# A change to a kernel

A Trainium2 kernel in Tile for eight cores. Each change is traced through the code before it is run; then its result is given, and at the end why.

## The inputs

From the reference program:

~~~python
kernel_name = 'mk_audio_tower_d1_tok_audfeat256_r4_a5d4a3'
~~~

The reference program's inputs, by name, type and shape, before any split over the cores:

~~~text
x: bfloat16 [64, 750, 64]
L0_tok_A_log: bfloat16 [3, 64, 64]
L0_tok_D: bfloat16 [3, 64]
L0_tok_W_dbc: bfloat16 [3, 129, 64]
L0_tok_W_dt: bfloat16 [3, 64, 1]
L0_tok_b_dt: bfloat16 [3, 64]
L0_attn_W1: bfloat16 [128, 64]
L0_attn_b1: bfloat16 [128]
L0_attn_W_ih: bfloat16 [192, 128]
L0_attn_b_ih: bfloat16 [192]
L0_attn_W_hh: bfloat16 [192, 64]
L0_attn_b_hh: bfloat16 [192]
L0_ffn_router_w: bfloat16 [8, 64]
L0_ffn_w1: bfloat16 [8, 64, 64]
L0_ffn_b1: bfloat16 [8, 64]
L0_ffn_w2: bfloat16 [8, 64, 64]
L0_ffn_b2: bfloat16 [8, 64]
~~~

## The kernel

This version passes the check below. Parts that the changes do not touch are left out, as marked.

~~~python
import heapq
from contextlib import ExitStack
import concourse.bass as bass
import concourse.tile as tile
from concourse import mybir
AF = mybir.ActivationFunctionType
ALU = mybir.AluOpType
AX = mybir.AxisListType
BF = mybir.dt.bfloat16
F32 = mybir.dt.float32
I32 = mybir.dt.int32
PSUM = bass.MemoryType.PSUM
NB = 8
STEPS = 187
CH = 11
NCH = STEPS // CH
KF = 8
JF = KF // 2
TS = [CH * 4, CH * 2, CH]
GROUPS = [(0, 7), (7, 15), (15, 17)]
LNG = [(0, 1), (1, 2), (2, 3)] + [(c, c + 2) for c in range(3, 17, 2)]
HR = 6
SCUT = [8, 4, 2]
CCUT = [2, 2, 1]
SESS = [(3, 7, 13), (7, 17, 40)]
EG = 1
NS0 = 3
PT = NB * CH
NDIR = 1
DEAD = 30.0
LC1 = 0.9400
LC2 = -0.2500
def input_shard_spec():
    return {"x": (("core_a", "core_b", "hbm"), None, None)}
def bc(ap, axis, n):
    a = ap.unsqueeze(axis)
    shape = list(a.shape)
    shape[axis] = n
    return a.broadcast_to(shape)
class Rec:
    SETS = {"E": {"exp", "tanh"}, "G": {"gelu", "tanh"}, "P": {"softplus"}}
    HOME = {"exp": "E", "tanh": "E", "gelu": "G", "softplus": "P"}
    def __init__(self, banks):
        self.ops, self.lw, self.rd, self.banks = [], {}, {}, banks
    def op(self, eng, occ, tail, fn, r=(), w=(), prio=0, acq=0, rel=0, tbl=None):
        i = len(self.ops)
        deps = set()
        for k in r:
            if k in self.lw:
                deps.add(self.lw[k])
            self.rd.setdefault(k, []).append(i)
        for k in w:
            if k in self.lw:
                deps.add(self.lw[k])
            deps.update(self.rd.get(k, ()))
            self.lw[k] = i
            self.rd[k] = []
        deps.discard(i)
        self.ops.append([eng, occ, tail, fn, deps, prio, acq, rel, tbl])
        return i
    def dve(self, n, fn, mode=1, ptr=0, **k):
        return self.op("DVE", (66 + n / mode) / 0.96 + 60 * ptr, 130, fn, **k)
    def scan(self, n, fn, **k):
        return self.op("DVE", (47 + 2 * n) / 0.96, 125, fn, **k)
    def act(self, n, fn, psum=False, ptr=0, **k):
        return self.op("ACT", (51 if psum else 93) + 0.833 * n + 93 * ptr, 152, fn, **k)
    def pool(self, n, fn, **k):
        return self.op("POOL", 142 + 1.887 * n, 150, fn, **k)
    def pe(self, n, fn, **k):
        return self.op("PE", 70 + 0.835 * n, 195, fn, **k)
    def dma(self, fn, lat=1900, **k):
        return self.op("SP", 400, lat, fn, **k)
    def schedule(self, slack=100, swpen=40, swslack=1200):
        ops = self.ops
        n = len(ops)
        left = [len(o[4]) for o in ops]
        users = [[] for _ in range(n)]
        for i, o in enumerate(ops):
            for d in o[4]:
                users[d].append(i)
        ready = [0.0] * n
        cand = {e: [] for e in ("PE", "ACT", "DVE", "POOL", "SP", "EXT")}
        free = {e: 0.0 for e in cand}
        start = [None] * n
        for i in range(n):
            if left[i] == 0:
                cand[ops[i][0]].append(i)
        banks = self.banks
        rel_ev = []
        tset = None
        done = 0
        ev = [(0.0, e) for e in cand]
        heapq.heapify(ev)
        seen = set()
        est = {}
        urg = {e: [i for i in range(n) if ops[i][0] == e and ops[i][5] <= -500] for e in cand}
        upos = {e: 0 for e in cand}
        def propagate(i, t):
            front = [i]
            est[i] = t
            for _ in range(8):
                nf = []
                for a in front:
                    f = est[a] + ops[a][1] + ops[a][2]
                    for u in users[a]:
                        if ops[u][5] <= -500 and start[u] is None and f > est.get(u, 0):
                            est[u] = f
                            nf.append(u)
                front = nf
        while done < n:
            if not ev:
                raise RuntimeError("stuck at %s: %s" % (t, [(i, ops[i][0], ops[i][5], [d for d in ops[i][4] if start[d] is None][:4]) for i in range(n) if start[i] is None and ops[i][5] > -400][:40]))
            t, _ = heapq.heappop(ev)
            if (t, 0) in seen:
                continue
            seen.add((t, 0))
            while rel_ev and rel_ev[0] <= t:
                heapq.heappop(rel_ev)
                banks += 1
            progress = True
            while progress:
                progress = False
                for e in cand:
                    if free[e] > t:
                        continue
                    best, bk = None, None
                    nxt, urgent = None, None
                    while upos[e] < len(urg[e]) and start[urg[e][upos[e]]] is not None:
                        upos[e] += 1
                    for i in urg[e][upos[e]:upos[e] + 3]:
                        x = est.get(i, -1)
                        if x > t and (urgent is None or x < urgent):
                            urgent = x
                    for i in cand[e]:
                        o = ops[i]
                        if ready[i] > t:
                            if nxt is None or ready[i] < nxt:
                                nxt = ready[i]
                            continue
                        if o[6] and banks < o[6]:
                            continue
                        key = o[5]
                        if o[8] and tset is not None and o[8] not in self.SETS[tset]:
                            key += swpen
                        if best is None or (key, i) < bk:
                            best, bk = i, (key, i)
                    if best is None:
                        if nxt is not None:
                            heapq.heappush(ev, (nxt, e))
                        continue
                    o = ops[best]
                    occ = o[1]
                    if e == "ACT" and o[8] and (tset is None or o[8] not in self.SETS[tset]):
                        occ += 1283
                    sw = e == "ACT" and o[8] and (tset is None or o[8] not in self.SETS[tset])
                    if urgent is not None and o[5] > -500 and t + occ > urgent + (swslack if sw else slack):
                        fit = None
                        for i in cand[e]:
                            q = ops[i]
                            if ready[i] <= t and not (q[6] and banks < q[6]) and t + q[1] <= urgent + slack and not (
                                    q[8] and tset is not None and q[8] not in self.SETS[tset]):
                                if fit is None or (q[5], i) < (ops[fit][5], fit):
                                    fit = i
                        if fit is None:
                            heapq.heappush(ev, (min(urgent, nxt) if nxt is not None else urgent, e))
                            continue
                        best = fit
# ... lines 168 to 185 left out
                    for u in users[best]:
                        lat = fin
                        ready[u] = max(ready[u], lat)
                        left[u] -= 1
                        if left[u] == 0:
# ... lines 191 to 193 left out
        order = sorted(range(n), key=lambda i: (start[i], i))
        return order
class Hold:
    def __init__(self):
        self.t = None
def record_all(X, part="main"):
    R = Rec(banks=6)
    def step_sizes(l, xt, bank):
        n = NB * TS[l]
        xf = xt[0:64].rearrange("p a b -> p (a b)")
        for i in range(n // PT):
            X.PE.matmul(bank[0:PT, n + i:n + i + 1], lhsT=xf[:, i * PT:(i + 1) * PT], rhs=X.w0b[0:64, l:l + 1], start=True, stop=True)
    def x0(c):
        p = c * 10 if c < NS0 else [z for a, b, z in SESS if a <= c < b][0]
        hd, hz = Hold(), Hold()
        direct = c < NS0
        def mm():
            hd.t = X.ps.tile([128, NB, 44], F32, name="ps")
            for b in range(0, NB, 2):
                X.PE.matmul(hd.t[:, b:b + 2].rearrange("p a b -> p (a b)"), lhsT=X.xtok(c, b // 2), rhs=X.idn[0:88, 0:88], start=True, stop=True)
        R.pe(500, mm, r=[("x", min(c, 1))], w=[("xps", c)], prio=p, acq=1)
        R.dve(352, lambda: X.V.tensor_copy(X.xt0[c][:], hd.t[:]), r=[("xps", c)], w=[("xt", 0, c)], prio=p, rel=1)
        def z():
            hz.t = X.ps.tile([128, 512], F32, name="ps")
            X.PE.matmul(hz.t[:, 0:352], lhsT=X.wz[:, 0], rhs=X.xt0[c][:], start=True, stop=True)
            step_sizes(0, X.xt0[c], hz.t)
# ... lines 220 to 222 left out
            def sp():
                X.S.activation(dlv, hz.t[:, 0:352], AF.Softplus, bias=X.bdt[:, 0:1])
                X.S.activation(X.dts[:, 4 * c:4 * c + 4], hz.t[0:PT, 352:356], AF.Copy)
            R.act(352 + 66, sp, psum=True, ptr=1, r=[("zps", c), ("bdtf",)], w=[("dl0", c), ("dts", 0, c)], prio=p, rel=1, tbl="softplus")
        else:
            def cp():
                X.S.activation(dlv, hz.t[:, 0:352], AF.Copy)
                X.S.activation(X.dts[:, 4 * c:4 * c + 4], hz.t[0:PT, 352:356], AF.Copy)
            R.act(352 + 66, cp, psum=True, r=[("zps", c)], w=[("dl0", c), ("dts", 0, c)], prio=p, rel=1)
    def softplus0(a, b, prio):
        n = (b - a) * 352
        v = X.dl0[:, a:b].rearrange("p c a b -> p (c a b)")
        R.act(n, lambda: X.S.activation(v, v, AF.Softplus, bias=X.bdt[:, 0:1]), ptr=1,
              w=[("dl0", c) for c in range(a, b)], prio=prio, tbl="softplus")
    def ssm(l, c):
        T, T2 = TS[l], TS[l] + 1
        N = NB * T
        p = c % 2
        pr = c * 10 + 4 + l
        K = lambda *a: (a[0], l, p) + a[1:]
# ... lines 243 to 253 left out
        flat = lambda t, a, b: t[:].rearrange("p j b t -> p (j b t)")[:, a * T2:b * T2]
        pairs = [(j, min(j + 2, JF)) for j in range(0, JF, 2)]
        direct = c < NDIR
        per = {0: 1, 1: 2, 2: JF}[l]
        banks = [(j, min(j + per, JF)) for j in range(0, JF, per)]
        hb_, hz, hg, hy = Hold(), Hold(), Hold(), Hold()
        def mb():
            hb_.t = X.ps.tile([128, NB, T], F32, name="ps")
            X.PE.matmul(hb_.t[:], lhsT=X.wbc[:, l], rhs=xt[0:64], start=True, stop=True)
        R.pe(N, mb, r=[xk, ("wbc", l)], w=[K("bps"), K("bct")], prio=pr, acq=1)
        R.act(N, lambda: X.S.activation(bct[:, :, 1:], hb_.t[:], AF.Copy), psum=True, r=[K("bps")], w=[K("bct")], prio=pr, rel=1)
        if not direct:
# ... lines 266 to 270 left out
            for g in range(2):
                for h in range(2):
                    dst = (W, CC)[g]
                    R.dma(lambda g=g, h=h, dst=dst: X.SY.dma_start(
                        out=dst[64 * h:64 * h + 64, 0:JF].rearrange("p j b t -> p j (b t)"),
                        in_=bd[g, h * JF:(h + 1) * JF, :].partition_broadcast(64)),
                        lat=1900 + N, r=[K("bcd", g)],
                        w=[K("W", j) for j in range(JF)] if (g == 0 and h == 0) else ([K("Wb")] if g == 0 else [K("C", h)]), prio=pr)
        else:
            hc_ = Hold()
            def mc():
                hc_.t = X.ps.tile([64, NB, T], F32, name="ps")
                X.PE.matmul(hc_.t[:], lhsT=X.wbc[:, l, 64:128], rhs=xt[0:64], start=True, stop=True)
            R.pe(N, mc, r=[xk, ("wbc", l)], w=[K("cps"), K("cc")], prio=pr + 0.5, acq=1)
            R.act(N, lambda: X.S.activation(cc[:, :, 1:], hc_.t[:], AF.Copy), psum=True, r=[K("cps")], w=[K("cc")], prio=pr + 0.5, rel=1)
        if l > 0:
            def mz():
                hz.t = X.ps.tile([128, 512], F32, name="ps")
                X.PE.matmul(hz.t[:, 0:N], lhsT=X.wz[:, l], rhs=xt[:], start=True, stop=True)
                step_sizes(l, xt, hz.t)
            zv = lambda: hz.t[:, 0:N].rearrange("p (b t) -> p b t", b=NB)
            dc = {1: 4 * NCH + 2 * c, 2: 6 * NCH + c}[l]
            nd = N // PT
            def relu():
                X.S.activation(rl[:], zv(), AF.Relu, bias=X.bdt[:, l:l + 1])
                X.S.activation(X.dts[:, dc:dc + nd], hz.t[0:PT, N:N + nd], AF.Copy)
            av, rl, vv, s0, f0 = [X.sp[l][i] for i in range(5)]
            q = lambda i: ("sp", l, i)
            R.pe(N + 100 * (N // PT), mz, r=[xk, ("wz", l)], w=[K("zps"), q(0), q(1)], prio=pr, acq=1)
            R.act(N, lambda: X.S.activation(av[:], zv(), AF.Abs, bias=X.bdt[:, l:l + 1]), psum=True, ptr=1, r=[K("zps")], w=[q(0)], prio=pr)
            R.act(N, lambda: X.S.activation(vv[:], av[:], AF.Exp, scale=-1.0), r=[q(0)], w=[q(2)], prio=pr, tbl="exp")
            R.act(N + 64, relu, psum=True, ptr=1, r=[K("zps")], w=[q(1), ("dts", l, c)], prio=pr, rel=1)
            R.dve(N, lambda: X.V.scalar_tensor_tensor(s0[:], vv[:], LC1 / LC2, vv[:], op0=ALU.add, op1=ALU.mult), r=[q(2)], w=[q(3)], prio=pr)
            R.act(N, lambda: X.S.activation(f0[:], s0[:], AF.Exp, scale=-LC2), r=[q(3)], w=[q(4)], prio=pr, tbl="exp")
            R.dve(N, lambda: X.V.scalar_tensor_tensor(f0[:], vv[:], 1.0, f0[:], op0=ALU.add, op1=ALU.mult), r=[q(2), q(4)], w=[q(4)], prio=pr)
            R.dve(N, lambda: X.V.scalar_tensor_tensor(f0[:], s0[:], LC2, f0[:], op0=ALU.mult, op1=ALU.add), r=[q(3), q(4)], w=[q(4)], prio=pr)
            R.dve(N, lambda: X.V.scalar_tensor_tensor(dl[:], f0[:], -1.0, rl[:], op0=ALU.add, op1=ALU.add), r=[q(4), q(1)], w=[dk], prio=pr)
        (R.dve if direct else R.pool)(N, lambda: (X.V if direct else X.G).tensor_tensor(HH[:, JF, :, 1:], dl[:], xt[:], op=ALU.mult), r=[dk, xk], w=[K("u")], prio=pr)
        for g in range(2) if direct else ():
            for a, b in banks:
                hq = Hold()
                def rep_(a=a, b=b, hq=hq, g=g):
                    hq.t = X.ps.tile([128, b - a, NB, T], F32, name="ps")
                    for j in range(a, b):
                        X.PE.matmul(hq.t[:, j - a], lhsT=X.wrep[:, l, g, j].rearrange("p a b -> p (a b)"), rhs=xt[0:64], start=True, stop=True)
                kw_ = [K("W", j) for j in range(a, b)] if g == 0 else [K("C", 0)]
                R.pe(N * (b - a), rep_, r=[xk, ("wrep", l, g)] + ([K("u")] if g == 0 else []), w=[K("rps", g, a)] + kw_, prio=pr + 0.3 * g, acq=1)
                if g == 0:
                    R.dve(N * (b - a), lambda a=a, b=b, hq=hq: X.V.tensor_tensor(
                        W[:, a:b, :, 1:], bc(HH[:, JF, :, 1:], 1, b - a), hq.t[:], op=ALU.mult), r=[K("u"), K("rps", g, a)], w=kw_, prio=pr, rel=1)
                else:
                    R.act(N * (b - a), lambda a=a, b=b, hq=hq: X.S.activation(CC[:, a:b, :, 1:], hq.t[:], AF.Copy), psum=True,
                          r=[K("rps", g, a)], w=kw_, prio=pr + 0.3, rel=1)
        for j in range(JF):
            R.act(N, lambda j=j: X.S.activation(da[:, j, :, 1:], dl[:], AF.Exp, scale=X.nega[:, l, j:j + 1]), ptr=1,
                  r=[dk, ("nega",)], w=[K("da", j)], prio=pr, tbl="exp")
        for a, b in pairs:
            if not direct:
                R.pool(N * (b - a), lambda a=a, b=b: X.G.tensor_tensor(W[:, a:b, :, 1:], bc(HH[:, JF, :, 1:], 1, b - a), W[:, a:b, :, 1:], op=ALU.mult),
                       r=[K("u"), K("Wb")] + [K("W", j) for j in range(a, b)], w=[K("W", j) for j in range(a, b)], prio=pr)
            if c == 0:
                R.pool(16, lambda a=a, b=b: X.G.memset(W[:, a:b, :, 0], 0.0), r=[K("Wb")], w=[K("Wc", a)], prio=pr)
            else:
                HP = X.hh[l][1 - p]
                R.pool(16, lambda a=a, b=b: X.G.tensor_copy(W[:, a:b, :, 0], HP[:, a:b, :, T]),
                       r=[K("Wb")] + [("h", l, 1 - p, i) for i in over(hrows, a * NB, b * NB)] + [K("W", j) for j in range(a, b)], w=[K("Wc", a)], prio=pr)
        R.pool(NB * T2, lambda: X.G.tensor_tensor(pd[:], bct[0:64], cc[:], op=ALU.mult), r=[K("bct"), K("cc")], w=[K("pd")], prio=pr)
        def mg():
            hg.t = X.ps.tile([128, NB, T], F32, name="ps")
            X.PE.matmul(hg.t[0:64], lhsT=X.mdead[:, 0:64], rhs=pd[:, :, 1:], start=True, stop=True)
        R.pe(N, mg, r=[K("pd"), ("mdead",)], w=[K("gps"), K("C", 2)], prio=pr, acq=1)
        R.act(N, lambda: X.S.activation(CC[0:64, JF, :, 1:], hg.t[0:64], AF.Copy), psum=True, r=[K("gps")], w=[K("C", 2)], prio=pr, rel=1)
        for n_, (a, b) in enumerate(hrows):
            js = range(a // NB, (b - 1) // NB + 1)
            R.scan((b - a) * T2, lambda a=a, b=b: X.V.tensor_tensor_scan(
                flat(HH, a, b), flat(da, a, b), flat(W, a, b), 0.0, op0=ALU.mult, op1=ALU.add),
                r=[K("da", j) for j in js] + [K("W", j) for j in js] + [K("Wc", j - j % 2) for j in js], w=[K("h", n_)], prio=pr)
        R.dve(NB * T2, lambda: X.V.tensor_tensor(W[0:64, JF].rearrange("p b t -> p (b t)"), HH[0:64, JF].rearrange("p b t -> p (b t)"),
                                                CC[0:64, JF].rearrange("p b t -> p (b t)"), op=ALU.mult),
              mode=2, r=[K("u"), K("C", 2)], w=[K("W", JF)], prio=pr)
        for n_, (a, b) in enumerate(crows):
            R.dve((b - a) * T2, lambda a=a, b=b: X.V.tensor_tensor(flat(W, a, b), flat(HH, a, b), flat(CC, a, b), op=ALU.mult),
                  mode=2, r=[K("C", 0), K("C", 1)] + [K("h", i) for i in over(hrows, a, b)], w=[K("Wm", n_)], prio=pr)
        if l < 2:
            M, TO, npar, i64, i128 = 128, T // 2, 2, X.iddh, X.iddh
        else:
            M, TO, npar, i64, i128 = 64, T, 1, X.idd, X.idd
        def first():
            hy.t = X.ps.tile([128, NB, TO], F32, name="ps")
            for par in range(npar):
                X.PE.matmul(hy.t[0:M], lhsT=X.wdd[:, l, 0:M], rhs=xt[0:64, :, par::npar], start=(par == 0), stop=False)
        R.pe(NB * TO * npar, first, r=[xk, K("W", JF) if not direct else K("Wm", 0), K("Wm", 0), ("wdd", l), ("idd",)], w=[K("yps")] + ([("xt", l + 1, p)] if l < 2 else []), prio=pr, acq=1)
        order = list(range(JF)) + [JF] if direct else [JF] + list(range(JF))
        for j in order:
            def red(j=j):
                for par in range(npar):
                    rows = slice(0, 64) if j == JF else slice(0, 128)
                    X.PE.matmul(hy.t[0:M], lhsT=i128[rows, 0:M], rhs=W[rows, j, :, 1 + par::npar], start=False,
                                stop=(par == npar - 1 and j == order[-1]))
            R.pe(NB * TO * npar, red, r=[K("W", j)] + ([K("Wb")] + [K("Wm", i) for i in over(crows, j * NB, j * NB + NB)] if j < JF else []), w=[K("yps")], prio=pr)
        if l < 2:
            nx = X.xt[l + 1][p]
            R.act(NB * TO, lambda: X.S.activation(nx[:], hy.t[:], AF.Copy), psum=True, r=[K("yps")], w=[("xt", l + 1, p)], prio=pr, rel=1)
        else:
            R.act(NB * TO, lambda: X.S.activation(X.hbc[c][:], hy.t[0:64], AF.Copy), psum=True, r=[K("yps")], w=[("hb", c)], prio=pr, rel=1)
    def rstd(tag, k, ve, rs, ti, n, pr, rv, wv):
        R.dve(n, lambda: X.V.tensor_scalar(rs().bitcast(I32), ve().bitcast(I32), -0.5, 1597463007.0, op0=ALU.mult, op1=ALU.add), r=[rv], w=[wv], prio=pr)
        for _ in range(2):
            R.dve(n, lambda: X.V.tensor_tensor(ti(), rs(), rs(), op=ALU.mult), r=[wv], w=[tag + (k, "ti")], prio=pr)
            R.dve(n, lambda: X.V.scalar_tensor_tensor(ti(), ti(), -0.5, ve(), op0=ALU.mult, op1=ALU.mult), r=[tag + (k, "ti"), rv], w=[tag + (k, "ti")], prio=pr)
            R.dve(n, lambda: X.V.scalar_tensor_tensor(rs(), ti(), 1.5, rs(), op0=ALU.add, op1=ALU.mult), r=[tag + (k, "ti"), wv], w=[wv], prio=pr)
    def pre_gru(i):
        c0, c1 = LNG[i]
        g = c1 - c0
        pr = (c1 - 1) * 10 + 7
        p = i % 2
        hx, ht, h1 = Hold(), Hold(), Hold()
        st, mv, rs, ti = [X.ln[p][i] for i in range(4)]
        sl = (c0 + 1) % HR
        h1o = X.h1[:, sl:sl + g].rearrange("p c a b -> p (c a b)")
        def m0():
            hx.t = X.ps.tile([PT, g, 64], F32, name="ps")
            for k in range(g):
                X.PE.matmul(hx.t[:, k], lhsT=X.hbc[c0 + k][:].rearrange("p a b -> p (a b)"), rhs=X.idn[0:64, 0:64], start=True, stop=True)
        R.pe(64 * g, m0, r=[("hb", c0 + k) for k in range(g)], w=[("lx", p)] + [("xnt", p, k) for k in range(g)], prio=pr, acq=1)
        for k in range(g):
            R.dve(64, lambda k=k: X.V.bn_stats(st[:, k], hx.t[:, k]), r=[("lx", p)], w=[("lst", p, k)], prio=pr)
            R.dve(26, lambda k=k: X.V.bn_aggr(mv[:, k], st[:, k]), r=[("lst", p, k)], w=[("lmv", p, k)], prio=pr)
        mvk = [("lmv", p, k) for k in range(g)]
        R.dve(g, lambda: X.V.tensor_scalar(rs[:, 2, 0:g], mv[:, 0:g, 1], 1e-5, None, op0=ALU.add), r=mvk, w=[("lve", p)], prio=pr)
        rstd(("l", p), 0, lambda: rs[:, 2, 0:g], lambda: rs[:, 0, 0:g], lambda: ti[:, 0:g], g, pr, ("lve", p), ("lrs", p))
        for k in range(g):
            R.dve(64, lambda k=k: X.V.tensor_scalar(X.xnt[p][:, k], hx.t[:, k], mv[:, k, 0:1], rs[:, 0, k:k + 1], op0=ALU.subtract, op1=ALU.mult), ptr=2,
                  r=[("lrs", p), ("lmv", p, k), ("lx", p)], w=[("xnt", p, k)], prio=pr, rel=int(k == g - 1))
        def m1():
            ht.t = X.ps.tile([64, g, PT], BF, name="ps")
            for k in range(g):
                X.PE.transpose(ht.t[:, k], X.xnt[p][:, k], X.idn[0:PT, 0:PT])
        R.pe(PT * g, m1, r=[("xnt", p, k) for k in range(g)], w=[("lt", p), ("xn", p)], prio=pr, acq=1)
        R.act(PT * g, lambda: X.S.activation(X.xn[p][:, 0:g], ht.t[:], AF.Copy), psum=True, r=[("lt", p)], w=[("xn", p)], prio=pr, rel=1)
        def m2():
            h1.t = X.ps.tile([128, g * PT], F32, name="ps")
            X.PE.matmul(h1.t[:], lhsT=X.w1t[:], rhs=X.xn[p][:, 0:g].rearrange("p a b -> p (a b)"), start=True, stop=True)
        R.pe(PT * g, m2, r=[("xn", p), ("gw",)], w=[("h1p", p)] + [("h1", sl + k) for k in range(g)], prio=pr, acq=1)
        R.act(PT * g, lambda: X.S.activation(h1o, h1.t[:], AF.Gelu, bias=X.b1[:, 0:1]), psum=True, ptr=1,
              r=[("h1p", p), ("gw",)], w=[("h1", sl + k) for k in range(g)], prio=pr, rel=1, tbl="gelu")
    def gru(c):
        sl = (c + 1) % HR
        hz = X.h1[:, sl]
        for i in range(CH):
            t = c * CH + i
            q = t % 2
            ha, hn = Hold(), Hold()
            def early(ha=ha, i=i):
                ha.t = X.psg.tile([128, 3 * NB], F32, name="pa")
                X.PE.matmul(ha.t[:, 0:NB], lhsT=X.wih[:, 0:128], rhs=hz[:, :, i], start=True, stop=False)
            def early2(hn=hn, i=i):
                hn.t = X.psg.tile([64, NB, 2], F32, name="pn")
                X.PE.matmul(hn.t[:], lhsT=X.bin_[:], rhs=X.slot01[:], start=True, stop=False)
                X.PE.matmul(hn.t[:, :, 1], lhsT=X.wih[:, 128:192], rhs=hz[:, :, i], start=False, stop=False)
            R.op("PE", 116, 150, early, r=[("h1", sl), ("gw",)], w=[("pa",)], prio=-400)
            R.op("PE", 152, 150, early2, r=[("h1", sl), ("gw",)], w=[("pn",)], prio=-400)
            hv = lambda t=t: X.hbuf[:, t, 0:24].rearrange("p (b k) -> p b k", k=3)[:, :, 2]
            def late(ha=ha, hv=hv):
                X.PE.matmul(ha.t[:, 0:NB], lhsT=X.whh[:, 0:128], rhs=hv(), start=False, stop=True)
            def late2(hn=hn, hv=hv):
                X.PE.matmul(hn.t[:], lhsT=X.whn[:], rhs=bc(hv(), 2, 2), start=False, stop=True)
            tt = lambda ha=ha: ha.t[0:64, NB:3 * NB]
            R.op("PE", 60, 195, late, r=[("hs", t)], w=[("pa",)], prio=-1000)
            R.op("PE", 60, 195, late2, r=[("hs", t)], w=[("pn",)], prio=-999)
            dd, z = X.d0[q], X.zz[q]
            R.op("ACT", 64, 152, lambda ha=ha, dd=dd: X.S.activation(dd[:, :, 1], ha.t[:, 0:NB], AF.Tanh, scale=0.5),
                 r=[("pa",)], w=[("dd", q)], prio=-1000, tbl="tanh")
            R.op("ACT", 100, 152, lambda z=z, dd=dd: X.S.activation(z[:, :, 2], dd[64:128, :, 1], AF.Copy, bias=0.5, scale=0.5),
                 r=[("dd", q)], w=[("zz", q)], prio=-999)
            R.op("DVE", 82, 135, lambda hn=hn, tt=tt, dd=dd: X.V.tensor_tensor_scan(
                tt(), dd[0:64].rearrange("p b k -> p (b k)"), hn.t[:].rearrange("p b k -> p (b k)"), 0.0, op0=ALU.mult, op1=ALU.add),
                r=[("pn",), ("dd", q)], w=[("pa",)], prio=-1000)
            R.op("ACT", 64, 152, lambda tt=tt, t=t: X.S.activation(
                X.hbuf[0:64, t, 1:25].rearrange("p (b k) -> p b k", k=3)[:, :, 0::2],
                bc(tt().rearrange("p (b k) -> p b k", k=2)[:, :, 1], 2, 2), AF.Tanh),
                r=[("pa",)], w=[("n", t)], prio=-1001, tbl="tanh")
            R.op("DVE", 99, 149, lambda z=z, t=t: X.V.tensor_tensor_scan(
                X.hbuf[0:64, t + 1, 0:24], z[:].rearrange("p b k -> p (b k)"), X.hbuf[0:64, t, 1:25], 0.0, op0=ALU.mult, op1=ALU.add),
                r=[("n", t), ("zz", q), ("hs", t)], w=[("hs", t + 1)], prio=-1000)
    def moe(gi):
        c0, c1 = GROUPS[gi]
        g = c1 - c0
        t0, t1 = c0 * CH, c1 * CH
        last = gi == len(GROUPS) - 1
        pr = (c1 + 1) * 10 if not last else 0
        ms = int(gi == len(GROUPS) - 1)
        M = X.moe[ms]
        key = lambda s: ("m", ms, s)
        hx, ht, hl, hc, ho = Hold(), Hold(), Hold(), Hold(), Hold()
        for c in range(c0, c1) if part == "main" else ():
            def add(c=c):
                go = X.hbuf[0:64, c * CH + 1:(c + 1) * CH + 1, 0:24].rearrange("p t (b k) -> p b t k", k=3)[:, :, :, 2]
                X.G.tensor_tensor(X.h2t[gi][:, :, (c - c0) * CH:(c - c0 + 1) * CH], X.hbc[c][:], go, op=ALU.add)
            R.pool(PT, add, r=[("hb", c)] + [("hs", t + 1) for t in range(c * CH, (c + 1) * CH)], w=[("m", "h2", c)], prio=pr)
        hk = [("m", "h2", c) for c in range(c0, c1)]
        def m0():
            hx.t = X.ps.tile([PT, g, 64], F32, name="ps")
            for k in range(g):
                X.PE.matmul(hx.t[:, k], lhsT=X.h2k(gi, k), rhs=X.idn[0:64, 0:64], start=True, stop=True)
        R.pe(g * 100, m0, r=hk + [("mw",)], w=[key("px")], prio=pr, acq=1)
        for k in range(g):
            R.dve(64, lambda k=k: X.V.bn_stats(M.st[:, k], hx.t[:, k]), r=[key("px")], w=[key(("st", k))], prio=pr)
            R.dve(26, lambda k=k: X.V.bn_aggr(M.mv[:, k], M.st[:, k]), r=[key(("st", k))], w=[key(("mv", k))], prio=pr)
        mvk = [key(("mv", k)) for k in range(g)]
        R.dve(g, lambda: X.V.tensor_scalar(M.ve[:, 0:g], M.mv[:, 0:g, 1], 1e-5, None, op0=ALU.add), r=mvk, w=[key("ve")], prio=pr)
        rstd(("m",), 0, lambda: M.ve[:, 0:g], lambda: M.rs[:, 0:g], lambda: M.ti[:, 0:g], g, pr, key("ve"), key("rs"))
        R.dve(g * 64, lambda: X.V.tensor_tensor(M.xc[:, 0:g], hx.t[:], M.mv[:, 0:g, 0:1].broadcast_to([PT, g, 64]), op=ALU.subtract),
              r=[key("px")] + mvk, w=[key("xc")], prio=pr, rel=1)
        R.dve(g * 64, lambda: X.V.tensor_tensor(M.tk[:, 0:g], M.xc[:, 0:g], bc(M.rs[:, 0:g], 2, 64), op=ALU.mult),
              r=[key("xc"), key("rs")], w=[key("tk")], prio=pr)
        def m1():
            ht.t = X.ps.tile([64, g, PT], BF, name="ps")
            for k in range(g):
                X.PE.transpose(ht.t[:, k], M.tk[:, k], X.idn[0:PT, 0:PT])
        R.pe(g * 100, m1, r=[key("tk")], w=[key("tp")], prio=pr, acq=1)
        hv = [(k, min(k + 4, g)) for k in range(0, g, 4)]
        for a, b in hv:
            R.act((b - a) * PT, lambda a=a, b=b: X.S.activation(M.tok[:, a:b], ht.t[:, a:b], AF.Copy), psum=True, r=[key("tp")], w=[key("tok")], prio=pr, rel=int(b == g))
        def m2():
            hl.t = X.ps.tile([PT, g, 8], F32, name="ps")
            for k in range(g):
                X.PE.matmul(hl.t[:, k], lhsT=M.tok[:, k], rhs=X.rwt[:], start=True, stop=True)
        R.pe(g * 60, m2, r=[key("tok")], w=[key("lp")], prio=pr, acq=1)
        for k in range(g):
            R.dve(8, lambda k=k: X.V.max(M.mx[:, k], hl.t[:, k]), r=[key("lp")], w=[key(("mx", k))], prio=pr)
        mxk = [key(("mx", k)) for k in range(g)]
        R.dve(g * 8, lambda: X.V.tensor_tensor(M.sel[:, 0:g], hl.t[:], M.mx[:, 0:g, 1:2].broadcast_to([PT, g, 8]), op=ALU.is_ge),
              r=[key("lp")] + mxk, w=[key("sel")], prio=pr)
        R.dve(g * 8, lambda: X.V.tensor_tensor(M.ee[:, 0:g], hl.t[:], M.mx[:, 0:g, 0:1].broadcast_to([PT, g, 8]), op=ALU.subtract),
              r=[key("lp")] + mxk, w=[key("ee")], prio=pr, rel=1)
        R.act(g * 8, lambda: X.S.activation(M.ee[:, 0:g], M.ee[:, 0:g], AF.Exp), r=[key("ee")], w=[key("ee")], prio=pr, tbl="exp")
        R.dve(g * 8, lambda: X.V.tensor_reduce(M.sa[:, 0:g], M.ee[:, 0:g], axis=AX.X, op=ALU.add), r=[key("ee")], w=[key("sa")], prio=pr)
# ... lines 509 to 514 left out
        def m3():
            hc.t = X.ps.tile([8, g, PT], BF, name="ps")
            for k in range(g):
                X.PE.transpose(hc.t[:, k], M.cw[:, k], X.idn[0:PT, 0:PT])
        R.pe(g * 60, m3, r=[key("cw")], w=[key("cp")], prio=pr, acq=1)
        for a, b in hv:
            R.act((b - a) * PT, lambda a=a, b=b: X.S.activation(M.ct[:, a:b], hc.t[:, a:b], AF.Copy), psum=True, r=[key("cp")], w=[key("ct")], prio=pr, rel=int(b == g))
        pcs = [(k, min(k + 4, g)) for k in range(0, g, 4)]
        for q in range(4):
            for ka, kb in pcs:
                hh, hm = Hold(), Hold()
                w = (kb - ka) * PT
                def m4(q=q, ka=ka, kb=kb, hh=hh, w=w):
                    hh.t = X.ps.tile([128, w], F32, name="ps")
                    X.PE.matmul(hh.t[:], lhsT=X.mw1[:, 2 * q:2 * q + 2].rearrange("p a b -> p (a b)"),
                                rhs=M.tok[:, ka:kb].rearrange("p a b -> p (a b)"), start=True, stop=True)
# ... lines 531 to 534 left out
                def m5(q=q, ka=ka, kb=kb, hm=hm, w=w):
                    hm.t = X.ps.tile([128, w], F32, name="ps")
                    X.PE.matmul(hm.t[:], lhsT=X.sele[:, q].rearrange("p a b -> p (a b)"),
                                rhs=M.ct[:, ka:kb].rearrange("p a b -> p (a b)"), start=True, stop=True)
# ... lines 539 to 542 left out
        for k in range(g):
            def m6(k=k):
                if k == 0:
                    ho.t = X.ps.tile([PT, g, 64], F32, name="ps")
                o = ho.t[:, k]
                X.PE.matmul(o, lhsT=X.h2k(gi, k), rhs=X.idn[0:64, 0:64], start=True, stop=False)
                X.PE.matmul(o, lhsT=M.tok[:, k], rhs=X.idn[0:64, 0:64], start=False, stop=False)
                X.PE.matmul(o, lhsT=M.ct[:, k], rhs=X.mb2[:], start=False, stop=False)
                for q in range(4):
                    X.PE.matmul(o, lhsT=M.gs[:, q, k], rhs=X.mw2[:, q], start=False, stop=(q == 3))
            R.pe(550, m6, r=hk + [key("tok"), key("ct")] + [key(("gs", q, ka)) for q in range(4) for ka, kb in pcs], w=[key("op")], prio=pr, acq=int(k == 0))
        R.act(g * 64, lambda: X.S.activation(X.ob[:, 1 + c0:1 + c1], ho.t[:], AF.Copy), psum=True, r=[key("op")], w=[("ob", gi)], prio=pr, rel=1)
    def check():
        Q, pr = X.ck, (NCH + 1) * 10
        ht, hb, hc = Hold(), Hold(), Hold()
        lo = [0, 4 * NCH, 6 * NCH, 7 * NCH]
        for l in range(3):
            for s_ in range(2):
                R.dve(lo[l + 1] - lo[l], lambda l=l, s_=s_: X.V.tensor_reduce(
                    Q.st[:, 3 * s_ + l:3 * s_ + l + 1], X.dts[:, lo[l]:lo[l + 1]], axis=AX.X, op=(ALU.min, ALU.max)[s_]),
                    r=[("dts", l, c) for c in range(NCH)] + [("mw",)], w=[("ck", "st", l, s_)], prio=pr)
        stk = [("ck", "st", l, s_) for l in range(3) for s_ in range(2)]
        def m0():
            ht.t = X.ps.tile([6, PT], F32, name="ps")
            X.PE.matmul(ht.t[:], lhsT=Q.st[:], rhs=Q.idf[0:PT, 0:PT], start=True, stop=True)
        R.pe(400, m0, r=stk, w=[("ck", "t")], prio=pr, acq=1)
        R.dve(PT, lambda: X.V.tensor_reduce(Q.mm[:, 0:1], ht.t[:], axis=AX.X, op=ALU.min), r=[("ck", "t")], w=[("ck", "m0")], prio=pr)
        R.dve(PT, lambda: X.V.tensor_reduce(Q.mm[:, 1:2], ht.t[:], axis=AX.X, op=ALU.max), r=[("ck", "t"), ("ck", "m0")], w=[("ck", "m1")], prio=pr, rel=1)
        R.dve(12, lambda: X.V.tensor_tensor(Q.dg[:], bc(Q.idf[0:6, 0:6], 2, 2), bc(Q.mm[:], 1, 6), op=ALU.mult),
              r=[("ck", "m0"), ("ck", "m1")], w=[("ck", "dg")], prio=pr)
        def m1():
            hb.t = X.ps.tile([64, 6, 2], F32, name="ps")
            X.PE.matmul(hb.t[:], lhsT=Q.one[0:6, 0:64], rhs=Q.dg[:], start=True, stop=True)
        R.pe(400, m1, r=[("ck", "dg")], w=[("ck", "b")], prio=pr, acq=1)
        V = lambda f, r, w, **k: R.dve(3, f, r=[("ck", a) for a in r], w=[("ck", a) for a in w], prio=pr, **k)
        V(lambda: X.V.tensor_tensor(Q.z[:, 0], hb.t[:, 0:3, 0], Q.wt[:], op=ALU.mult), ["b"], ["z0"])
        V(lambda: X.V.tensor_tensor(Q.z[:, 1], hb.t[:, 3:6, 1], Q.wt[:], op=ALU.mult), ["b", "z0"], ["z1"], rel=1)
        V(lambda: X.V.tensor_tensor(Q.z[:, 0], Q.z[:, 0], Q.z[:, 1], op=ALU.min), ["z0", "z1"], ["z0"])
        V(lambda: X.V.tensor_tensor(Q.z[:, 0], Q.z[:, 0], X.bdt[0:64, :], op=ALU.add), ["z0"], ["z0"])
        R.act(3, lambda: X.S.activation(Q.v[:, 0], Q.z[:, 0], AF.Abs), r=[("ck", "z0")], w=[("ck", "v")], prio=pr)
# ... lines 583 to 589 left out
        def m2():
            hc.t = X.ps.tile([1, 3], F32, name="ps")
            X.PE.matmul(hc.t[:], lhsT=Q.one[0:64, 0:1], rhs=Q.ok[:], start=True, stop=True)
        R.pe(100, m2, r=[("ck", "ok")], w=[("ck", "c")], prio=pr, acq=1)
        V(lambda: X.V.tensor_reduce(Q.cnt[:], hc.t[:], axis=AX.X, op=ALU.add), ["c"], ["cnt"], rel=1)
        V(lambda: X.V.tensor_copy(X.ob[0:1, 0, 0:1], Q.cnt[:]), ["cnt"], ["own"])
        R.op("POOL", 6500, 1000, X.gather0, r=[("ck", "own"), ("hb", NCH - 1)] + [("ob", gi) for gi in range(EG)], w=[("ev0",)], prio=400)
        R.dma(X.flags, r=[("ev0",)], w=[("ck", "fl")], prio=400)
        V(lambda: X.V.tensor_reduce(Q.cnt[:], Q.fl[:], axis=AX.X, op=ALU.min), ["fl", "cnt", "own"], ["cnt"])
        V(lambda: X.V.tensor_copy(Q.flag[:], Q.cnt[:]), ["cnt"], ["flag"])
        for gi in range(EG):
            R.dma(lambda gi=gi: X.store(gi, X.ev0, 1), r=[("ev0",)], w=[("st", gi)], prio=401)
    if part == "gru":
        pre_gru(0)
        gru(0)
        return R
    if part == "moe":
        for gi in range(len(GROUPS)):
            moe(gi)
        return R
    gof = {c1 - 1: i for i, (c0, c1) in enumerate(GROUPS)}
    lof = {c1 - 1: i for i, (c0, c1) in enumerate(LNG)}
    for k, t in (("x", 0), 3300), (("wzr",), 3800), (("bdt",), 5200), (("wdbc",), 5200), (("alog",), 6500), (("x", 1), 11500):
        R.op("EXT", 0, t, lambda: None, w=[k])
    R.op("SP", 7000, 0, lambda: None, prio=-300)
    R.op("POOL", 7200, 0, lambda: None, prio=-300)
    X.prep(R)
    for c in range(NCH):
        x0(c)
    for z in SESS:
        softplus0(*z)
    for c in range(NCH):
        for l in range(3):
            ssm(l, c)
        if c in lof:
            pre_gru(lof[c])
            for k in range(*LNG[lof[c]]):
                gru(k)
        if c == NCH - 1:
            check()
        if c in gof:
            moe(gof[c])
    return R
class NS:
    pass
def moe_tiles(mp, i):
    M = NS()
    GM = max(c1 - c0 for c0, c1 in (GROUPS[-1:] if i else GROUPS))
    for nm, shape, dt in (("st", [PT, GM, 6], F32), ("mv", [PT, GM, 2], F32), ("ve", [PT, GM], F32),
                          ("rs", [PT, GM], F32), ("ti", [PT, GM], F32), ("xc", [PT, GM, 64], F32), ("tk", [PT, GM, 64], BF),
                          ("tok", [64, GM, PT], BF), ("mx", [PT, GM, 8], F32), ("sel", [PT, GM, 8], F32), ("ee", [PT, GM, 8], F32),
                          ("sa", [PT, GM], F32), ("s2", [PT, GM], F32), ("cw", [PT, GM, 8], BF), ("ct", [8, GM, PT], BF),
                          ("gs", [128, 4, GM, PT], BF)):
        setattr(M, nm, mp.tile(shape, dt, name=f"m{i}_{nm}"))
    return M
def ln_tiles(mp):
    return [(mp.tile([PT, 2, 6], F32, name=f"st{i}"), mp.tile([PT, 2, 2], F32, name=f"mv{i}"),
             mp.tile([PT, 3, 2], F32, name=f"rs{i}"), mp.tile([PT, 2], F32, name=f"ti{i}")) for i in range(2)]
def dense(tc, X, ins):
    V, S, G, PE, SY = X.V, X.S, X.G, X.PE, X.SY
    JA, JG = 32, 4
    x = ins["x"]
    with ExitStack() as es:
        one = es.enter_context(tc.tile_pool(name="fb1", bufs=1))
        two = es.enter_context(tc.tile_pool(name="fb2", bufs=2))
        drm = es.enter_context(tc.tile_pool(name="fbd", bufs=1, space=bass.MemoryType.DRAM))
        alog = one.tile([128, 3, JA], BF, name="f_alog")
        nega = one.tile([128, 3, JA], F32, name="f_nega")
# ... lines 658 to 661 left out
        carry = [one.tile([128, JA, NB], BF, name=f"f_carry{l}") for l in range(3)]
        for l in range(3):
            V.memset(carry[l][:], 0.0)
        h2 = one.tile([64, NB, STEPS], BF, name="f_h2")
        Y = NS()
        Y.__dict__.update(X.__dict__)
        Y.hbuf = one.tile([66, CH + 1, 26], BF, name="f_hbuf")
        V.memset(Y.hbuf[64:66], 1.0)
        V.memset(Y.hbuf[0:64], 0.0)
        Y.hbc = [one.tile([64, NB, CH], BF, name="f_hb")]
        Y.ln = ln_tiles(one)
        Y.xnt = [one.tile([PT, 2, 64], BF, name="f_xnt")]
        Y.xn = [one.tile([64, 2, PT], BF, name="f_xn")]
        Y.moe = [moe_tiles(one, 0)] * 2
        with tc.For_i(0, NCH, 1) as c:
            xtok = two.tile([44, NB, 2, 64], BF, name="f_xtok")
            for h in range(2):
                SY.dma_start(out=xtok[:, :, h], in_=x[:, bass.ds(c * 44, 44), :].rearrange("b t d -> t b d"))
            pt = X.ps.tile([128, NB, 44], F32, name="ps")
            for b in range(NB):
                PE.matmul(pt[:, b], lhsT=xtok[:, b].rearrange("p a b -> p (a b)"), rhs=X.idn[0:44, 0:44], start=True, stop=True)
            xt = two.tile([128, NB, 44], BF, name="f_xt0")
            V.tensor_copy(xt[:], pt[:])
            for l in range(3):
                T, T2 = TS[l], TS[l] + 1
                N = NB * T
                pz = X.ps.tile([128, NB, T], F32, name="ps")
                PE.matmul(pz[:], lhsT=X.wz[:, l], rhs=xt[:], start=True, stop=True)
                dl = two.tile([128, NB, T], F32, name=f"f_dl{l}")
                S.activation(dl[:], pz[:], AF.Softplus, bias=X.bdt[:, l:l + 1])
                pb = X.ps.tile([128, NB, T], F32, name="ps")
                PE.matmul(pb[:], lhsT=X.wbc[:, l], rhs=xt[0:64], start=True, stop=True)
                bct = two.tile([128, N], BF, name=f"f_bct{l}")
                S.activation(bct[:], pb[:].rearrange("p a b -> p (a b)"), AF.Copy)
                bcd = drm.tile([128, N], BF, name=f"f_bcd{l}")
                SY.dma_start(out=bcd[:], in_=bct[:])
                u = two.tile([128, NB, T], BF, name=f"f_u{l}")
                V.tensor_tensor(u[:], dl[:], xt[:], op=ALU.mult)
                npar = 2 if l < 2 else 1
                M = 128 if l < 2 else 64
                red = X.iddh if l < 2 else X.idd
                py = X.ps.tile([128, NB, T // npar], F32, name="ps")
                for par in range(npar):
                    PE.matmul(py[0:M], lhsT=X.wdd[:, l, 0:M], rhs=xt[0:64, :, par::npar], start=(par == 0), stop=False)
                for a in range(0, JA, JG):
                    bb = two.tile([128, 2, JG, N], BF, name=f"f_bb{l}")
# ... lines 708 to 711 left out
                    da = two.tile([128, JG, NB, T2], F32, name=f"f_da{l}")
                    w = two.tile([128, JG, NB, T2], BF, name=f"f_w{l}")
                    hh = two.tile([128, JG, NB, T2], BF, name=f"f_hh{l}")
# ... lines 715 to 722 left out
                    chm = two.tile([128, JG, NB, T], BF, name=f"f_ch{l}")
# ... lines 724 to 728 left out
                if l < 2:
                    xt = two.tile([128, NB, T // 2], BF, name=f"f_xt{l + 1}")
# ... lines 731 to 737 left out
            V.tensor_tensor(h2[:, :, bass.ds(c * CH, CH)], Y.hbc[0][:], go, op=ALU.add)
        for t, (c0, c1) in zip(X.h2t, GROUPS):
            V.tensor_copy(t[:], h2[:, :, c0 * CH:c1 * CH])
        for o in record_all(Y, "moe").ops:
            o[3]()
def kernel(tc, ins, outs):
# ... lines 744 to 746 left out
    V, S, G, PE, SY = nc.vector, nc.scalar, nc.gpsimd, nc.tensor, nc.sync
    X = NS()
    X.V, X.S, X.G, X.PE, X.SY = V, S, G, PE, SY
    es = ExitStack()
    with es:
        cst = es.enter_context(tc.tile_pool(name="cst", bufs=1))
        X.ps = es.enter_context(tc.tile_pool(name="ps", bufs=6, space=PSUM))
        X.psg = es.enter_context(tc.tile_pool(name="psg", bufs=1, space=PSUM))
        dram = es.enter_context(tc.tile_pool(name="dram", bufs=1, space=bass.MemoryType.DRAM))
        ps = X.ps
        def ctile(shape, dt, name):
            return cst.tile(shape, dt, name=name)
        xst = es.enter_context(tc.tile_pool(name="xst", bufs=1))
        xc0 = xst.tile([88, NB // 2, 2, 64], BF, name="xc0")
        xcr = xst.tile([88, NCH - 1, NB // 2, 2, 64], BF, name="xcr")
# ... lines 762 to 772 left out
        for h in range(2):
            P = slice(64 * h, 64 * h + 64)
# ... lines 775 to 777 left out
        for h in range(2):
            P = slice(64 * h, 64 * h + 64)
# ... lines 780 to 782 left out
        G.affine_select(out=idn[:], in_=idn[:], compare_op=ALU.not_equal, fill=1.0, base=0,
                        pattern=[[-1, 128]], channel_multiplier=1)
        xr = x[:, 44:44 * NCH, :].rearrange("b (c t) d -> b t c d", t=44)
        for b in range(NB):
            q = slice(44 * (b % 2), 44 * (b % 2) + 44)
# ... lines 788 to 816 left out
        X.zz = [ctile([64, NB, 3], F32, f"zz_{i}") for i in range(2)]
        X.h1 = ctile([128, HR, NB, CH], BF, "h1")
        rwr = ctile([8, 64], BF, "rwr")
        X.mw1 = ctile([64, 8, 64], BF, "mw1")
# ... lines 821 to 825 left out
        X.sele = ctile([8, 4, 2, 64], BF, "sele")
        X.dts = ctile([PT, 7 * NCH], F32, "dts")
        Q = X.ck = NS()
        alr = ctile([64, 3, 64 - KF], BF, "alr")
# ... lines 830 to 835 left out
        def wz_prep(l):
            V.tensor_scalar(zf[l][:], bc(wtrow[:, l], 1, 2), w0[:, l:l + 1], None, op0=ALU.mult)
            z = zf[l][:].rearrange("p a b -> p (a b)")
            V.tensor_copy(zh[l][:], z)
            V.tensor_copy(X.wz[0:64, l], zh[l][0:64])
            V.tensor_sub(X.wz[64:128, l], z[64:128], zh[l][64:128])
        def pet(dst, src, ident, rows, cols):
            pt = ps.tile([rows, cols], BF, name="ps")
            PE.transpose(pt[:], src, ident)
            V.tensor_copy(dst, pt[:])
        def prep(R):
            h = [Hold() for _ in range(16)]
            def tr(i, dst, src, ident, rows, cols, r, w, prio):
                def f():
                    h[i].t = ps.tile([rows, cols], BF, name="ps")
                    PE.transpose(h[i].t[:], src(), ident())
                R.pe(cols, f, r=r, w=[("tp", i)], prio=prio, acq=1)
                R.dve(cols, lambda: V.tensor_copy(dst(), h[i].t[:]), r=[("tp", i)], w=w, prio=prio, rel=1)
            def ld(key, out, src, prio, q=SY):
                R.dma(lambda: q.dma_start(out=out(), in_=src()), w=[key], prio=prio)
# ... lines 856 to 886 left out
                    def rp(e, l=l, g=g):
                        src = X.wbc[:, l, 64 * g:64 * g + KF].rearrange("p (h j) -> p j h", h=2)
                        (e.activation(X.wrep[:, l, g], bc(src, 3, 64), AF.Copy) if e is S else e.tensor_copy(X.wrep[:, l, g], bc(src, 3, 64)))
# ... lines 890 to 894 left out
            P = 5
# ... lines 896 to 913 left out
            def small():
                V.memset(X.slot01[:], 0.0)
                V.memset(X.slot01[:, :, 1], 1.0)
                V.memset(X.hbuf[0:64, 0], 0.0)
                for i in range(2):
                    V.memset(X.d0[i][:], 0.0)
                    V.memset(X.zz[i][:], 0.0)
                    V.memset(X.zz[i][:, :, 1], -1.0)
            R.dve(400, small, w=[("dd", 0), ("dd", 1), ("zz", 0), ("zz", 1), ("hs", 0), ("gw0", 7)], prio=P)
            HQ = 47
# ... lines 924 to 926 left out
            P = 45
# ... lines 928 to 936 left out
            R.pool(500, lambda: [G.memset(X.sele[:], 0.0), G.affine_select(
                out=X.sele[:], in_=X.sele[:], compare_op=ALU.not_equal, fill=1.0, base=0, pattern=[[-2, 4], [-1, 2], [0, 64]], channel_multiplier=1)],
                w=[("mw0", 5)], prio=P)
            R.dve(170, lambda: V.tensor_reduce(Q.am[:], alr[:], axis=AX.X, op=ALU.min), r=[("alr",)], w=[("am",)], prio=P)
            R.act(3, lambda: S.activation(Q.am[:], Q.am[:], AF.Exp), r=[("am",)], w=[("am",)], prio=P, tbl="exp")
            R.dve(3, lambda: V.tensor_copy(Q.wt[:], wtb[:]), r=[("wtb",)], w=[("mw0", 6)], prio=P)
            R.pool(130, lambda: [G.tensor_copy(Q.idf[:], idn[0:PT, 0:PT]), G.memset(Q.one[:], 1.0)], w=[("mw0", 7)], prio=P)
            R.pe(1, lambda: None, r=[("mw0", i) for i in range(8)] + [("am",)], w=[("mw",)], prio=P)
        X.prep = prep
        X.hbc = [ctile([64, NB, CH], BF, f"hb{c}") for c in range(NCH)]
        X.ob = ctile([PT, NCH + 1, 64], BF, "ob")
        X.h2t = [ctile([64, NB, (c1 - c0) * CH], BF, f"h2_{c0}") for c0, c1 in GROUPS]
        main = ExitStack()
        mp = main.enter_context(tc.tile_pool(name="mp", bufs=1))
        X.xt0 = [mp.tile([128, NB, 44], BF, name=f"xt0_{c}") for c in range(NCH)]
        X.dl0 = mp.tile([128, NCH, NB, 44], F32, name="dl0")
        two = lambda shape, dt, nm: [mp.tile(shape, dt, name=f"{nm}_{i}") for i in range(2)]
        X.da, X.w, X.hh, X.cb, X.bct, X.cc, X.pd, X.bcd, X.dl, X.sp, X.xt = [[None] * 3 for _ in range(11)]
        for l in (0, 1, 2):
# ... lines 956 to 963 left out
            X.bcd[l] = [dram.tile([2, KF, NB * T2], BF, name=f"bcd{l}_{i}") for i in range(2)]
            if l:
                X.dl[l] = two([128, NB, T], F32, f"dl{l}")
                X.xt[l] = two([128, NB, T], BF, f"xt{l}")
                X.sp[l] = [mp.tile([128, NB, T], F32, name=f"sp{l}_{i}") for i in range(5)]
# ... lines 969 to 971 left out
        X.moe = [moe_tiles(mp, i) for i in range(2)]
        X.h2k = lambda gi, k: X.h2t[gi][:].rearrange("p b (q k) -> p (b q) k", k=GROUPS[gi][1] - GROUPS[gi][0])[:, :, k]
        CE = GROUPS[EG - 1][1]
        X.ev0 = dram.tile([8, PT, CE + 1, 64], BF, name="ev0")
        every = dram.tile([8, PT, NCH - CE, 64], BF, name="every")
        G.memset(X.ob[:, 0], 0.0)
        def gather(dst, src):
            with tc.collective(replica_groups=[list(range(8))], shared_outs=[dst], sems=1) as cc:
                (recv,) = cc.sems
                inc = cc.remote_dma_broadcast_einops(dst, src, remote_sem=recv, repeat="R p f -> S R p f")
                cc.wait_inc(recv, inc, acquire=[dst])
        def store(gi, src, off, q=SY):
            c0, c1 = GROUPS[gi]
            q.dma_start(out=out[:, c0 * CH:c1 * CH, :].rearrange("b (q k) d -> b q (k d)", k=c1 - c0),
                        in_=src[:, :, off + c0:off + c1].rearrange("r (b q) k d -> (r b) q (k d)", b=NB))
        X.store = store
        X.gather0 = lambda: gather(X.ev0[:].rearrange("r p a b -> r p (a b)"), X.ob[:, 0:CE + 1].rearrange("p a b -> p (a b)"))
        X.flags = lambda: SY.dma_start(out=Q.fl[:], in_=X.ev0[:, 0, 0, 0:1].rearrange("r f -> f r"))
        R = record_all(X)
        order = R.schedule()
        ET = mybir.EngineType
        with tc.manual_schedule(engines={ET.PE, ET.Activation, ET.DVE, ET.Pool, ET.SP}):
            for i in order:
                R.ops[i][3]()
        main.close()
        good = nc.values_load(Q.flag[0:1, 0:1], min_val=0, max_val=192)
        with tc.If(good < 192):
            with tc.For_i(0, 1, 1):
                dense(tc, X, ins)
            X.gather0()
            for gi in range(EG):
                store(gi, X.ev0, 1)
        gather(every[:].rearrange("r p a b -> r p (a b)"), X.ob[:, CE + 1:].rearrange("p a b -> p (a b)"))
        for gi in range(EG, len(GROUPS)):
            store(gi, every, -CE, (SY, S)[gi % 2])
~~~

## The check

Each version is built for the chip and then run in the instruction-level simulator with its race detector on. The run must end, and the outputs must be finite and agree with the reference within bounds. A version can fail by a data race, a semaphore race, a deadlock, NaN or inf, wrong values, a read of memory that it has not written, or a refusal by the build. The simulator fills memory that was never written with NaN and refuses most reads of bytes that still belong to an earlier tile. Tile gives a tile its slot at its first write; tiles of one tag take their slots in the order in which the code first writes them, while other ready work may be reordered; a deadlock over slots is found when the kernel is built.

## Change 1, to the kernel above

~~~diff
--- before.py
+++ after.py
@@ -17,13 +17,13 @@
 KF = 8
 JF = KF // 2
 TS = [CH * 4, CH * 2, CH]
-GROUPS = [(0, 7), (7, 15), (15, 17)]
+GROUPS = [(0, 8), (8, 14), (14, 16), (16, 17)]
 LNG = [(0, 1), (1, 2), (2, 3)] + [(c, c + 2) for c in range(3, 17, 2)]
 HR = 6
 SCUT = [8, 4, 2]
 CCUT = [2, 2, 1]
-SESS = [(3, 7, 13), (7, 17, 40)]
-EG = 1
+SESS = [(3, 7, 18), (7, 17, 40)]
+EG = 2
 NS0 = 3
 PT = NB * CH
 NDIR = 1
@@ -69,7 +69,7 @@
     def pe(self, n, fn, **k):
         return self.op("PE", 70 + 0.835 * n, 195, fn, **k)
     def dma(self, fn, lat=1900, **k):
-        return self.op("SP", 400, lat, fn, **k)
+        return self.op("SP", 476, lat, fn, **k)
     def schedule(self, slack=100, swpen=40, swslack=1200):
         ops = self.ops
         n = len(ops)
~~~

### Trace

1. The diff, hunk by hunk.
 - `GROUPS` goes from three to four groups, sizes 8, 6, 2, 1. This touches the `h2t` tiles, `moe` tiles, `ob` columns, `gof`, keys `("m", ms, s)`, and PSUM tag "ps" inside `moe`.
 - `SESS` changes the first priority from 13 to 18, touching x0 and softplus order for chunks 3 to 6.
 - `EG` 1 to 2 touches `CE`, `ev0`, `every`, gather0's reads, and the three store loops.
 - `dma` occupancy 400 to 476 touches only the scheduler model.

2. Coverage of chunks. The groups are 0-8, 8-14, 14-16, 16-17: 17 chunks, no gap. `gof` is {7:0, 13:1, 15:2, 16:3}. At c = 16 `check()` is recorded before `moe(3)`. Does gather0 find its writers? Its `r` names `("ob", 0)` and `("ob", 1)`, whose writers were recorded at c = 7 and 13, so `lw` holds both.

3. Gather widths. `CE = GROUPS[1][1]` = 14. `ev0` is [8, 88, 15, 64], and the source `X.ob[:, 0:15]` has 15 columns. Group 0 writes ob 1:9, group 1 writes 9:15, and column 0 comes from the memset and `own`. All 15 are written before gather0. `every` is [8, 88, 3, 64], and `X.ob[:, 15:]` is 18 - 15 = 3 columns: group 2 writes 15:17, group 3 writes 17:18.

4. Stores. From `ev0` with offset 1: group 0 reads 1:9, group 1 reads 9:15. From `every` with offset -14: group 2 reads 0:2, group 3 reads 2:3. Output rows are 0:88, 88:154, 154:176, 176:187, disjoint. With k = 6, (q k) = 66 gives q = 11; with k = 1, q = 11. Queues are SP for group 2 and ACT for group 3. The 128-byte runs of group 3 are slow by the Trainium skill's DMA page (line rate needs 512 B), but name other bytes than group 2's.

5. Tile sizes for the last group. `moe_tiles(mp, 1)` takes `GROUPS[-1:]`, so GM = 1, and only gi = 3 has `ms = 1`, g = 1. Slices `0:1`, `hv` = [(0,1)] and `pcs` = [(0,1)] fit. Groups 0, 1, 2 use GM = 8. `h2k` for g = 6 has b stride 66 = 11*6, so (b q) merges; for g = 1 likewise.

6. PSUM size. Largest `hx`: 8*64*4 = 2048 bytes, one bank exactly. `ht`: 8*88*2 = 1408. A four-chunk piece: 352*4 = 1408. The Trainium skill's PSUM page gives 2 KiB per bank, so all fit.

7. Three groups now share `moe[0]`. Could group 2 overwrite group 1's data? `tok` is rewritten after `m2` and `m6` readers, since `r` names `key("tok")`; `mv`, `xc`, `tk`, `ct` have readers recorded under the same keys. `gs` uses `("gs", q, ka)`; group 2 has only ka = 0, covering chunks 0:2, a subset of group 1's 0:4 under the same key. The `gs` writers are left out. For actual accesses Tile adds the semaphores.

8. Could banks run out in a cycle? Group 2's `ht` waits on `tok` readers of group 1, whose `m6` needs hh, hm and ho banks. Only one `ht` of this set can wait, as `tp` is rewritten after the previous copies. That leaves five of six, and the other printed chains release without needing that `ht`. gather0 waits on ob 1, whose producers do not read gather0's results. The scheduler's left-out lines are not guessed.

9. `SESS` 18. Softplus writes `("dl0", c)` for c 3 to 6, so it follows the copies and precedes `ssm(0, 3)` by key whatever the priority. `x0` uses the same 18. The occupancy 476 changes start times, not `deps`.

10. Fallback `dense`. `zip(X.h2t, GROUPS)` has four pairs; `Y.moe` repeats one GM = 8 tile set, issued in record order with Tile's dependencies. Its `gather0` and two stores match steps 3 and 4.

11. Space. `moe[1]` shrinks from GM 2 to 1; `h2t` totals the same elements with one more tile, names `h2_0`, `h2_8`, `h2_14`, `h2_16`. Any growth could only be padding.

12. Weighing. No printed line yields a fault. The riskiest new access is gather0's read of ob columns 9:15, closed by `[("ob", gi) for gi in range(EG)]`. The remaining risk is the altered schedule order in unseen lines. The forecast is a pass.

Verdict before the run: it passes the check (chance of passing: 86 in 100).

### Result

The version read memory that it had not written, or went out of bounds.

~~~text
concourse.bass_interp.WorkerFailure: Worker process crashed during simulation: 1 (exit code 1), 2 (exit code 1), 3 (exit code 1), 4 (exit code 1), 5 (exit code 1), 6 (exit code 1), 7 (exit code 1), 8 (exit code 1)
Worker 1 raised RuntimeError: Attempt to read data for sbuf tensor hbuf_178 (id: 44) accessed memory that's uninitialized
(The other workers' errors are in this exception's `raised`, and on stderr.)
~~~

## Trying a fix

The message says that `hbuf` was read before it was written. `moe`'s `add` reads `hbuf` and names `("hs", t + 1)`, which finds its writer only if `gru` was recorded earlier. `gof` records a group at its last chunk, but `gru` is recorded per `LNG` entry, at `c1 - 1`. Group (0, 8) is recorded at c = 7, while `gru(7)` waits for c = 8, the end of (7, 9). The keys ("hs", 78) to ("hs", 88) have no writer, and the later scans are even ordered after the read. The old ends 7, 15, 17 were ends in `LNG`. In the new `GROUPS`, 14 and 16 repeat the slip with (13, 15) and (15, 17). `moe` must be recorded after the covering entry. Shifting `LNG` to even starts would make `sl:sl + g` reach 5:7 in a ring of `HR` = 6.

~~~diff
--- before.py
+++ after.py
@@ -608,5 +608,5 @@
             moe(gi)
         return R
-    gof = {c1 - 1: i for i, (c0, c1) in enumerate(GROUPS)}
+    gof = [min(b for a, b in LNG if b >= c1) - 1 for c0, c1 in GROUPS]
     lof = {c1 - 1: i for i, (c0, c1) in enumerate(LNG)}
     for k, t in (("x", 0), 3300), (("wzr",), 3800), (("bdt",), 5200), (("wdbc",), 5200), (("alog",), 6500), (("x", 1), 11500):
@@ -628,6 +628,7 @@
         if c == NCH - 1:
             check()
-        if c in gof:
-            moe(gof[c])
+        for gi, e in enumerate(gof):
+            if e == c:
+                moe(gi)
     return R
 class NS:
~~~

The groups are now recorded at c = 8, 14, 16, 16, each after every `gru` whose state its `add` reads. `check()` still finds both `ob` writers, recorded at 8 and 14. Groups 2 and 3 follow it in order. Tile counts and sizes do not change. The remaining risk is the new bank order, with three groups sharing `moe[0]`, and left-out lines or a second fault in the gathers and stores that the first one hid. A pass is likely. Chance of passing: 88 in 100.

The patched version passed the check.

The run confirms that recording each group at the end of its covering `LNG` entry is enough; the patched version was not run on a chip. It cures the fault: each `add` now has its scans as producers. `GROUPS`, `SESS`, `EG` and the 476 all stay, though no run tested one of them alone. Regrouping `LNG`, with both `sl` lines moved to match, is another place to mend.

## Why change 1 failed

`Rec.op` finds a read's producer only in `self.lw`, so a key with no earlier writer adds no dependency. The read still enters `self.rd`, and `deps.update(self.rd.get(k, ()))` then puts the later writer behind it on every schedule. Before the change the last chunks of the groups, 6, 14 and 16, were all keys of `lof`, which kept the adds safe.

The rule comes from the code, the refusal from the message. On a chip the add would take whatever `hbuf` held there instead of the GRU outputs; this was not run.

The trace in hindsight. The dictionary that step 2 wrote down for `gof` is right, but the step stopped short. It tested only whether gather0 finds the `ob` writers. It did not ask whether the writers of each group's other inputs were already recorded. The add's `r` list, `[("hs", t + 1) for t in range(c * CH, (c + 1) * CH)]`, was never tested against `lw`, and no step worked out `lof`.

Comparing the two dictionaries shows it: `lof` holds 6 and 8 but not 7, 12 and 14 but not 13, 14 and 16 but not 15. Three of the four groups read too early.

Step 7 tested the shared `moe[0]` tiles but not the add that feeds the groups. Step 12 was therefore false in naming gather0's read of `ob` 9:15 as the riskiest access, and in finding that no printed line yields a fault. It was also false in placing the remaining risk in the schedule order of unseen lines: the fault is in the printed recording order and holds on every schedule. The patched version leaves the scheduler as it was and moves only the points of recording.

To carry over. When group bounds change in a recorder that takes dependencies only from earlier-recorded writes, list for each group the point where it is recorded and the point where each producer of its read keys is recorded. A read recorded before its writer gets no wait on that writer and even forces the writer behind it.
